# A change to a kernel

A Trainium2 kernel in raw Bass. Each change is traced through the code before it is run; then its result is given, and at the end why.

## The inputs

From the reference program:

~~~python
kernel_name = 'mk_xattn_seq_d1_seqx_r2_13e2b8'
_drawn_inputs = setup_inputs
def setup_inputs(seed: int=0):
    np.random.seed(seed)
    _w = jnp.asarray
    def _rec_inputs():
        import jax
        import jax.numpy as jnp
        _rk = jax.random.key(seed)
        x = -0.0002928 + 1 * jax.random.normal(jax.random.fold_in(_rk, 1), (8, 1024, 512), jnp.float32)
        _lenS = 1024 - jax.random.randint(jax.random.fold_in(_rk, 7), (8,), 0, max(1, 1024 // 4) + 1, jnp.int32)
        _lenS2 = 64 - jax.random.randint(jax.random.fold_in(_rk, 8), (8,), 0, max(1, 64 // 4) + 1, jnp.int32)
        _ctx_1024P = jax.random.normal(jax.random.fold_in(_rk, 11), (8, 16, 512), jnp.float32)
        _ctx_1024c = jax.random.dirichlet(jax.random.fold_in(_rk, 511), 0.3 * jnp.ones((16,), jnp.float32), (8, 64))
        _ctx_1024t = jnp.einsum('bsk,bkd->bsd', _ctx_1024c, _ctx_1024P)
        _ctx_1024t = _ctx_1024t * jax.lax.rsqrt(jnp.mean(jnp.square(_ctx_1024t)) + 1e-12) * 0.953939
        ctx_1024 = -1.39393e-06 + 0.999914 * (_ctx_1024t + 0.3 * jax.random.normal(jax.random.fold_in(_rk, 611), (8, 64, 512), jnp.float32))
        return (x, ctx_1024)
    x, ctx_1024 = _rec_inputs()
    def _L0_xattn_setup():
        import jax, jax.numpy as jnp
        import numpy as np
        D_MODEL = 512
        NUM_HEADS = 16
        D_K = D_MODEL // NUM_HEADS
        LN_EPS = 1e-05
        key = jax.random.key(seed)
        ks = jax.random.split(key, 9)
        B, S = (2, 1024)
        scale = 1.0 / np.sqrt(D_MODEL)
        return {'query': jax.random.normal(ks[0], (B, S, D_MODEL), jnp.float32), 'key': jax.random.normal(ks[1], (B, S, D_MODEL), jnp.float32), 'value': jax.random.normal(ks[2], (B, S, D_MODEL), jnp.float32), 'w_q': jax.random.normal(ks[3], (D_MODEL, D_MODEL), jnp.float32) * scale, 'w_k': jax.random.normal(ks[4], (D_MODEL, D_MODEL), jnp.float32) * scale, 'w_v': jax.random.normal(ks[5], (D_MODEL, D_MODEL), jnp.float32) * scale, 'w_o': jax.random.normal(ks[6], (D_MODEL, D_MODEL), jnp.float32) * scale, 'b_o': jnp.zeros((D_MODEL,), jnp.float32), 'ln_gamma': jnp.ones((D_MODEL,), jnp.float32), 'ln_beta': jnp.zeros((D_MODEL,), jnp.float32)}
    _L0_xattn_all = _L0_xattn_setup()
    _L0_xattn_in = {k: v for k, v in _L0_xattn_all.items() if k in ('w_q', 'w_k', 'w_v', 'w_o', 'b_o', 'ln_gamma', 'ln_beta')}
    del _L0_xattn_all
    return {'x': x, 'ctx_1024': ctx_1024, 'L0_xattn_w_q': _L0_xattn_in['w_q'], 'L0_xattn_w_k': _L0_xattn_in['w_k'], 'L0_xattn_w_v': _L0_xattn_in['w_v'], 'L0_xattn_w_o': _L0_xattn_in['w_o'], 'L0_xattn_b_o': _L0_xattn_in['b_o'], 'L0_xattn_ln_gamma': _L0_xattn_in['ln_gamma'], 'L0_xattn_ln_beta': _L0_xattn_in['ln_beta']}
def setup_inputs(seed=0):
    import zlib
    import numpy as np
    out = dict(_drawn_inputs(seed))
    spreads = {'L0_xattn_b_o': (0.0, 0.1),
     'L0_xattn_ln_gamma': (1.0, 0.2),
     'L0_xattn_ln_beta': (0.0, 0.1)}
    factors = {}
    for name, (base, spread) in spreads.items():
        noise = np.random.default_rng([zlib.crc32(name.encode()), seed]).standard_normal(out[name].shape)
        drawn = base * np.exp(spread * noise) if base else spread * noise
        out[name] = jnp.asarray(drawn.astype(out[name].dtype))
    for name, factor in factors.items():
        out[name] = (out[name] * factor).astype(out[name].dtype)
    return out
~~~

## The kernel

This version passes the check below. Parts that the changes do not touch are left out, as marked.

~~~python
from contextlib import ExitStack
import concourse.bass as bass
from concourse import mybir
def cross_attention_kernel(nc, xT, x, ctxT, wqT, wkT, wvT, woT, b_o, gamma, beta, out):
    fp32, fp32r = mybir.dt.float32, mybir.dt.float32r
    ALU, ACT, AX = mybir.AluOpType, mybir.ActivationFunctionType, mybir.AxisListType
    P = 128
    DM, ROWS = xT.shape
    CTX_ROWS = ctxT.shape[1]
    BATCHES, HEADS = 8, 16
    KEYS = CTX_ROWS // BATCHES
    DK = DM // HEADS
    KT = DM // P
    CHUNK = 512
    CHUNKS = ROWS // CHUNK
    G = KT
    SLOTS = CHUNKS * G
    TILES = ROWS // P
# ... lines 19 to 24 stand in the diff
    assert CHUNKS == 2 * BATCHES and 2 * KEYS == P and KT * P == DM and TILES == SLOTS and DK == 32
    def wait(eng, sem, value):
        if value > 0:
            eng.wait_ge(sem, value)
    xT_v = xT.rearrange("(k p) n -> k p n", p=P)
    ctxT_v, wqT_v, wkT_v, wvT_v, woT_v = (
        a.rearrange("(k p) n -> k p n", p=P) for a in (ctxT, wqT, wkT, wvT, woT))
    with ExitStack() as ctx:
        def sb(name, shape, dt, stack=ctx):
            return stack.enter_context(nc.sbuf_tensor(name, shape, dt))
        def sem(name):
            return ctx.enter_context(nc.semaphore(name))
        def tiled(names, dt, stack=ctx):
# ... lines 38 to 45 stand in the diff
        kbd_hi, kbd_lo = sb("kbd_hi", [P, 2, G, P], fp32r), sb("kbd_lo", [P, 2, G, P], fp32r)
        gamma_row, beta_row, bias_row = (sb(n, [P, DM], fp32) for n in ("gamma_row", "beta_row", "bias_row"))
        signs = sb("signs", [P, 2, KEYS], fp32)
        select = sb("select", [P, P], fp32r)
# ... lines 50 to 66 stand in the diff
            wk_lo, wk_hi, ctx_lo, ctx_hi = tiled(("wk_lo", "wk_hi", "ctx_lo", "ctx_hi"), fp32r, first)
        c_hi, c_lo = [None, None], [None, None]
        for odd in range(2):
            c_hi[odd] = sb(f"c_hi{odd}", [P, G, CHUNK], fp32r)
            c_lo[odd] = sb(f"c_lo{odd}", [P, G, CHUNK], fp32r)
        def ps(name, banks):
            return ctx.enter_context(nc.psum_tensor(name, [P, banks, 512], fp32))
        ps_s, ps_c, ps_q, ps_o = ps("ps_s", 4), ps("ps_c", 2), ps("ps_q", 1), ps("ps_o", 1)
        def out_bank(i):
            return (ps_q if i >= TILES - OUT_LAG and i % 2 else ps_o)[:, 0, :]
        ctx_loaded, wk_loaded, wv_loaded, wq_loaded, wo_loaded = (
# ... lines 78 to 84 stand in the diff
        select_filled = sem("select_filled")
        first_keys_hi_done, first_keys_lo_done = sem("first_keys_hi_done"), sem("first_keys_lo_done")
        keys_product, keys_hi_done, keys_lo_done = sem("keys_product"), sem("keys_hi_done"), sem("keys_lo_done")
        values_product, even_values_done, odd_values_done = (
            sem("values_product"), sem("even_values_done"), sem("odd_values_done"))
        kbd_filled = [sem(f"kbd_filled{s}") for s in range(2)]
        ctx_hi_done, wk_hi_done, wq_hi_done, wv_hi_done, wo_hi_done = (
            sem(f"{n}_hi_done") for n in ("ctx", "wk", "wq", "wv", "wo"))
        ctx_lo_done, wk_lo_done, wq_lo_done, wv_lo_done, wo_lo_done = (
            sem(f"{n}_lo_done") for n in ("ctx", "wk", "wq", "wv", "wo"))
        x_hi_done, x_lo_done = sem("x_hi_done"), sem("x_lo_done")
        q_product, q_hi_done, q_lo_done = sem("q_product"), sem("q_hi_done"), sem("q_lo_done")
        scores_done, turned_done, half_max_done = sem("scores_done"), sem("turned_done"), sem("half_max_done")
        upper_max_done, row_max_done, max_hi_done = sem("upper_max_done"), sem("row_max_done"), sem("max_hi_done")
        max_lo_done, max_turned_done, max_rows_filled = (
            sem("max_lo_done"), sem("max_turned_done"), sem("max_rows_filled"))
        first_halves_done = sem("first_halves_done")
        shifted_done, exp_done = sem("shifted_done"), sem("exp_done")
        c_product, log_sum_done, inverse_done, c_raw_done = (
            sem(n) for n in ("c_product", "log_sum_done", "inverse_done", "c_raw_done"))
        c_hi_done, c_lo_done = sem("c_hi_done"), sem("c_lo_done")
        o_product, z_done, stats_done, mean_var_done = (
            sem(n) for n in ("o_product", "z_done", "stats_done", "mean_var_done"))
        log_var_done, rstd_done, shift_done, normed_done, scaled_done, y_done = (
            sem(n) for n in ("log_var_done", "rstd_done", "shift_done", "normed_done", "scaled_done", "y_done"))
        last_scaled_done, last_y_done = sem("last_scaled_done"), sem("last_y_done")
# ... lines 111 to 121 left out
        def _(sp):
# ... lines 123 to 136 left out
            sp.wait_ge(consts_done, 1)
            for pair in range(2):
                for part in range(2):
                    for head in range(2):
                        row = 64 * pair + 8 * part + 4 * head + pair
                        sp.dma_start(select[row:row + 1, KEYS * head:KEYS * (head + 1)].bitcast(fp32),
                                     signs[0:1, part, :]).then_inc(select_filled, 16)
            for u in range(KT, SPLIT_AHEAD + 3):
                sp.wait_ge(x_lo_done, u - KT + 1)
# ... lines 146 to 194 stand in the diff
        def _(pe):
            def three_passes(dst, pairs, first=True, last=True):
                passes = [p for (l_hi, l_lo), (r_hi, r_lo) in pairs
                          for p in ((l_lo, r_hi), (l_hi, r_lo), (l_hi, r_hi))]
                for n, (lhs, rhs) in enumerate(passes):
                    mm = nc.tensor.matmul(dst, lhs, rhs, start=(first and n == 0),
                                          stop=(last and n == len(passes) - 1))
                return mm
# ... lines 203 to 205 left out
            for k in range(KT):
                pe.wait_ge(ctx_lo_done, k + 1)
                pe.wait_ge(wk_lo_done, k + 1)
                for g in range(G):
                    dims = slice(g * P, (g + 1) * P)
                    mm = three_passes(ps_s[:, g, :], [((wk_hi[:, k, dims], wk_lo[:, k, dims]),
                                                       (ctx_hi[:, k, :], ctx_lo[:, k, :]))],
                                      first=(k == 0), last=(k == KT - 1))
                    if k == KT - 1:
                        mm.then_inc(keys_product, 1)
            def project_queries(n):
                c, g = divmod(n, G)
                wait(pe, q_lo_done, n)
                if g == 0 and c > 0:
                    pe.wait_ge(x_lo_done, KT * (c + 1))
                for k in range(KT):
                    if n == 0:
                        pe.wait_ge(x_lo_done, k + 1)
                        pe.wait_ge(wq_lo_done, k + 1)
                    mm = three_passes(ps_q[:, 0, :], [
                        ((wq_hi[:, k, g * P:(g + 1) * P], wq_lo[:, k, g * P:(g + 1) * P]),
                         (x_hi[:, c % 2, k, :], x_lo[:, c % 2, k, :]))], first=(k == 0), last=(k == KT - 1))
                mm.then_inc(q_product, 1)
            def project_values(b2):
# ... lines 230 to 232 left out
                for k in range(KT):
                    if b2 == 0:
                        pe.wait_ge(wv_lo_done, k + 1)
                    mm = three_passes(ps_o[:, 0, :], [((ctx_hi[:, k, keys], ctx_lo[:, k, keys]),
                                                       (wv_hi[:, k, :], wv_lo[:, k, :]))],
                                      first=(k == 0), last=(k == KT - 1))
                mm.then_inc(values_product, 1)
            def score(n):
                b, g, s = n // PER_BATCH, n % G, n % 2
                wait(pe, q_lo_done, n + 1)
# ... lines 243 to 245 left out
                elif n % PER_BATCH == 0:
                    pe.wait_ge(kbd_filled[b % 2], 16 * 8 * ((b + 1) // 2))
                wait(pe, exp_done, n - 1)
# ... lines 249 to 255 stand in the diff
                if n == 0:
                    pe.wait_ge(select_filled, 16 * 8)
                pe.wait_ge(max_rows_filled, 64 * (n + 1))
                for pair in range(2):
                    rows = slice(64 * pair, 64 * (pair + 1))
                    mm = nc.tensor.matmul(ps_s[:, 2 * (n % 2) + pair, :], select[rows, :], max_rows[rows, :],
                                          start=False, stop=True, skip_group_check=True)
                mm.then_inc(shifted_done, 1)
            def combine_values(n):
                b, g = n // PER_BATCH, n % G
                pe.wait_ge(exp_done, n + 1)
                wait(pe, c_raw_done, n)
# ... lines 268 to 271 left out
                for what in range(2):
                    for pair in range(2):
                        for head in range(2):
                            rows, col = slice(64 * head, 64 * (head + 1)), 64 * (what ^ head) + 32 * pair
                            mm = nc.tensor.matmul(ps_c[col:col + DK, head, :],
# ... lines 277 to 283 stand in the diff
                elif i < TILES - OUT_LAG:
                    pe.wait_ge(z_done, i)
# ... lines 286 to 298 stand in the diff
                lower, upper = slice(0, 64), slice(64, 128)
                dims, tile = slice(g * P, (g + 1) * P), slice(t * P, (t + 1) * P)
                w, x_ = (wq_hi, wq_lo), (x_hi, x_lo)
                cx, wo = (c_hi[oc % 2], c_lo[oc % 2]), (wo_hi, wo_lo)
                def query(half, k, step):
                    l, r = ((1, 0), (0, 1), (0, 0))[step]
                    return nc.tensor.matmul(ps_q[:, 0, :], w[l][half, k, dims], x_[r][half, qc % 2, k, :],
# ... lines 306 to 312 left out
                if not second:
# ... lines 314 to 319 left out
                    for k in range(KT):
# ... lines 321 to 324 left out
                        for step in range(3):
                            query(lower, k, step)
                            mm = output(upper, k, step)
                    mm.then_inc(first_halves_done, 1)
                else:
                    pe.wait_ge(first_halves_done, i + 1)
                    for k in range(KT):
                        for step in range(3):
                            mm_q, mm_o = query(upper, k, step), output(lower, k, step)
                            if k == KT - 1 and step == 2:
# ... lines 335 to 368 stand in the diff
            nc.scalar.preload_act_table_set("natural_log_exp_and_others")
            def to_hi(dst, src):
                return nc.scalar.activation(dst, src, ACT.Copy)
            def split_hi(hi, raw, k, loaded, done, value=16):
                act.wait_ge(loaded[k], value)
                to_hi(hi[:, k, :], raw[:, k, :]).then_inc(done, 1)
            def split_x(u):
                c, k = divmod(u, KT)
                act.wait_ge(xT_loaded[k], 16 * (c + 1))
                if k == 0:
                    wait(act, q_product, KT * (c - 1))
                to_hi(x_hi[:, c % 2, k, :], xT_raw[:, k, :]).then_inc(x_hi_done, 1)
            def even_values(b2):
                act.wait_ge(values_product, b2 + 1)
                for head in range(2):
# ... lines 384 to 392 stand in the diff
                nc.scalar.activation(max_hl[:, 1, :], max_hl[:, 0, :].bitcast(fp32), ACT.Identity, scale=-1.0
                                     ).then_inc(max_hi_done, 1)
            def log_sums(n):
                act.wait_ge(c_product, n + 1)
                wait(act, c_raw_done, n)
                nc.scalar.activation(inverse[0:64, :], ps_c[64:128, 0, :], ACT.Ln)
                nc.scalar.activation(inverse[64:128, :], ps_c[0:64, 1, :], ACT.Ln).then_inc(log_sum_done, 1)
            def invert_sums(n):
                act.wait_ge(log_sum_done, n + 1)
                nc.scalar.activation(inverse[:, :], inverse[:, :], ACT.Exp, scale=-1.0).then_inc(inverse_done, 1)
            def context_to_hi(n):
                c, g = divmod(n, G)
                if n == 0:
                    act.wait_ge(keys_product, G)
                if n == G:
                    act.wait_ge(values_product, KT)
                if g == 0:
                    wait(act, o_product, G * (c - 1))
# ... lines 411 to 429 stand in the diff
                wait(act, c_product, n - 1)
                nc.scalar.activation(probs[:, n % 2, :, :], ps_s[:, 2 * (n % 2):2 * (n % 2) + 2, :], ACT.Exp,
                                     scale=SCALE).then_inc(exp_done, 1)
# ... lines 433 to 435 left out
            for k in range(KT):
                split_hi(wq_hi, wq_raw, k, wq_loaded, wq_hi_done)
            for u in range(KT):
                split_x(u)
            for g in range(G):
                act.wait_ge(keys_product, g + 1)
                to_hi(keys_hi[:, :, g, :], ps_s[:, g, :].rearrange("p (b k) -> p b k", k=KEYS)).then_inc(keys_hi_done, 1)
            act.wait_ge(keys_zeroed, 2)
            act.wait_ge(keys_hi_done, G)
            for j in range(4):
                to_hi(key_blocks(kbd_hi, 0, j), keys_hi[DK * j:DK * (j + 1), 0, :, :].bitcast(fp32)
                      ).then_inc(first_keys_hi_done, 1)
            queries_to_hi(0)
# ... lines 449 to 456 stand in the diff
                split_x(t + SPLIT_AHEAD)
# ... lines 458 to 513 stand in the diff
                return nc.vector.tensor_tensor(dst, whole, hi.bitcast(fp32), ALU.subtract)
            def split_lo(raw, hi, lo, k, hi_done, lo_done):
                dve.wait_ge(hi_done, k + 1)
                to_lo(lo[:, k, :], raw[:, k, :], hi[:, k, :]).then_inc(lo_done, 1)
            def odd_values(b2):
                dve.wait_ge(values_product, b2 + 1)
                for head in range(2):
                    nc.vector.tensor_copy(values[64 * head:64 * (head + 1), 2 * b2 + 1, :, :, :],
# ... lines 522 to 528 stand in the diff
                split_lo(ctx_raw, ctx_hi, ctx_lo, k, ctx_hi_done, ctx_lo_done)
                split_lo(wk_raw, wk_hi, wk_lo, k, wk_hi_done, wk_lo_done)
            for k in range(KT):
                split_lo(wq_raw, wq_hi, wq_lo, k, wq_hi_done, wq_lo_done)
            for k in range(KT):
                dve.wait_ge(x_hi_done, k + 1)
                to_lo(x_lo[:, 0, k, :], xT_raw[:, k, :], x_hi[:, 0, k, :]).then_inc(x_lo_done, 1)
# ... lines 536 to 544 left out
            def turn_scores(n):
                s = n % 2
                dve.wait_ge(scores_done, n + 1)
                nc.vector.transpose(turned[:, :], ps_s[:, 2 * s:2 * s + 2, :].rearrange("p b r -> p (b r)")
                                    ).then_inc(turned_done, 1)
            def half_maxima(n):
                dve.wait_ge(turned_done, n + 1)
                nc.vector.tensor_reduce(half_max[:, 0, :], turned[:, :].rearrange("p (b i) -> p b i", i=32),
                                        axis=AX.X, op=ALU.max).then_inc(half_max_done, 1)
            def fold_halves(n):
                dve.wait_ge(half_max_done, n + 1)
                if n == 0:
                    dve.wait_ge(consts_done, 1)
                for first in (0, 64):
                    nc.vector.tensor_reduce(half_max[first:first + 32, 1, :],
                                            half_max[first + 32:first + 64, 0, :].unsqueeze(2),
                                            axis=AX.X, op=ALU.max).then_inc(upper_max_done, 1)
                dve.wait_ge(upper_max_done, 2 * (n + 1))
                wait(dve, max_hi_done, n)
                nc.vector.tensor_reduce(max_hl[:, 0, :].bitcast(fp32), half_max[:, :, :].rearrange("p h b -> p b h"),
                                        axis=AX.X, op=ALU.max).then_inc(row_max_done, 1)
            def turn_max(n):
                dve.wait_ge(max_hi_done, n + 1)
                nc.vector.tensor_reduce(max_hl[:, 2, :].bitcast(fp32),
                                        max_hl[:, 0:2, :].bitcast(fp32).rearrange("p h b -> p b h"),
                                        axis=AX.X, op=ALU.add).then_inc(max_lo_done, 1)
                dve.wait_ge(max_lo_done, n + 1)
                wait(dve, max_rows_filled, 64 * n)
                nc.vector.transpose(max_turned[:, :, :].rearrange("p h b -> p (h b)"),
                                    max_hl[:, 1:3, :].bitcast(fp32).rearrange("p h b -> p (h b)")
                                    ).then_inc(max_turned_done, 1)
            def divide(n):
                dve.wait_ge(inverse_done, n + 1)
                wait(dve, c_lo_done, n)
                nc.vector.tensor_tensor(c_raw[0:64, :], ps_c[0:64, 0, :], inverse[0:64, :], ALU.mult)
# ... lines 580 to 646 stand in the diff
            nc.gpsimd.memset(signs[:, 0, :], 1.0)
            nc.gpsimd.memset(signs[:, 1, :], -1.0)
            nc.gpsimd.memset(half_max[:, 1, :], 0.0)
            nc.gpsimd.memset(max_rows[:, :].bitcast(fp32), 0.0)
            nc.gpsimd.memset(select[:, :].bitcast(fp32), 0.0).then_inc(consts_done, 1)
            nc.gpsimd.memset(ones[:, :], 1.0).then_inc(ones_done, 1)
            for k in range(KT):
                pool.wait_ge(wv_loaded[k], 16)
                nc.gpsimd.tensor_copy(wv_hi[:, k, :], wv_raw[:, k, :]).then_inc(wv_hi_done, 1)
# ... lines 656 to 658 left out
            def split_x(u):
                c, k = divmod(u, KT)
                pool.wait_ge(x_hi_done, u + 1)
                if u == KT:
                    pool.wait_ge(x_lo_done, KT)
                nc.gpsimd.tensor_tensor(x_lo[:, c % 2, k, :], xT_raw[:, k, :],
                                        x_hi[:, c % 2, k, :].bitcast(fp32), ALU.subtract).then_inc(x_lo_done, 1)
            def context_to_lo(n):
                c, g = divmod(n, G)
                pool.wait_ge(c_hi_done, n + 1)
                nc.gpsimd.tensor_tensor(c_lo[c % 2][:, g, :], c_raw[:, :], c_hi[c % 2][:, g, :].bitcast(fp32),
                                        ALU.subtract).then_inc(c_lo_done, 1)
# ... lines 671 to 683 stand in the diff
                s = i % 4
                if i == 0:
                    pool.wait_ge(gains_loaded, 32)
                pool.wait_ge(normed_done, i + 1)
                nc.gpsimd.tensor_tensor(y[:, s, :], y[:, s, :], gamma_row[:, :], ALU.mult).then_inc(scaled_done, 1)
                pool.wait_ge(scaled_done, i + 1)
                nc.gpsimd.tensor_tensor(y[:, s, :], y[:, s, :], beta_row[:, :], ALU.add).then_inc(y_done, 1)
            for u in range(KT, SPLIT_AHEAD):
                split_x(u)
            for t in range(OUT_LAG):
                split_x(t + SPLIT_AHEAD)
                if 3 <= t < 3 + KT:
                    k = t - 3
# ... lines 697 to 739 stand in the diff
    import concourse.bacc as bacc
    from concourse.bass_utils import run_bass_kernel_spmd
    x = np.asarray(x)
    rows = x.reshape(-1, x.shape[-1])
    ctx_rows = np.asarray(ctx_1024).reshape(-1, x.shape[-1])
    arrays = {"xT": rows.T, "x": rows, "ctxT": ctx_rows.T,
# ... lines 746 to 757 left out
~~~

## The check

Each version is built for the chip and then run in the instruction-level simulator with its race detector on. The run must end, and the outputs must be finite and agree with the reference within bounds. A version can fail by a data race, a semaphore race, a deadlock, NaN or inf, wrong values, a read of memory that it has not written, or a refusal by the build. The simulator fills memory that was never written with NaN and refuses most reads of bytes that still belong to an earlier tile.

## Change 1, to the kernel above

~~~diff
--- before.py
+++ after.py
@@ -19,6 +19,7 @@
     PER_BATCH = SLOTS // BATCHES
     OUT_LAG = 7
     SPLIT_AHEAD = 5
+    BY_DVE = 2
     WARM = 10
     SCALE = float(DK) ** -0.5
     EPS = 1e-5
@@ -38,8 +39,11 @@
             return [sb(name, [P, KT, DM], dt, stack) for name in names]
         with ExitStack() as raw:
             wq_raw, wo_raw, wv_raw = tiled(("wq_raw", "wo_raw", "wv_raw"), fp32, raw)
-        wq_lo, wo_lo, wv_lo = tiled(("wq_lo", "wo_lo", "wv_lo"), fp32r)
-        wq_hi, wo_hi, wv_hi = tiled(("wq_hi", "wo_hi", "wv_hi"), fp32r)
+        wq_lo, wo_lo = tiled(("wq_lo", "wo_lo"), fp32r)
+        with ExitStack() as first:
+            wv_lo, wv_hi = tiled(("wv_lo", "wv_hi"), fp32r, first)
+        z, y = (sb(n, [P, 4, DM], fp32) for n in ("z", "y"))
+        wq_hi, wo_hi = tiled(("wq_hi", "wo_hi"), fp32r)
         keys_hi, keys_lo = (sb(n, [P, BATCHES, G, KEYS], fp32r) for n in ("keys_hi", "keys_lo"))
         values = sb("values", [P, BATCHES, G, 2, DK], fp32)
         ones = sb("ones", [P, DK], fp32)
@@ -50,17 +54,17 @@
         eps_column = sb("eps_column", [P, 1], fp32)
         xT_raw = sb("xT_raw", [P, KT, CHUNK], fp32)
         x_hi, x_lo = sb("x_hi", [P, 2, KT, CHUNK], fp32r), sb("x_lo", [P, 2, KT, CHUNK], fp32r)
-        q_hi, q_lo = sb("q_hi", [P, CHUNK], fp32r), sb("q_lo", [P, CHUNK], fp32r)
+        q_hi, q_lo = sb("q_hi", [P, 2, CHUNK], fp32r), sb("q_lo", [P, 2, CHUNK], fp32r)
         turned = sb("turned", [P, 2 * CHUNK], fp32)
         half_max = sb("half_max", [P, 2, 32], fp32)
         max_hl, max_turned = sb("max_hl", [P, 3, 32], fp32r), sb("max_turned", [P, 2, 32], fp32)
         max_rows = sb("max_rows", [P, CHUNK], fp32r)
         probs = sb("probs", [P, 2, 2, CHUNK], fp32)
         inverse, c_raw = sb("inverse", [P, CHUNK], fp32), sb("c_raw", [P, CHUNK], fp32)
-        x_raw, z, y = sb("x_raw", [P, 2, DM], fp32), sb("z", [P, 2, DM], fp32), sb("y", [P, 4, DM], fp32)
-        stats = sb("stats", [P, 2, 6], fp32)
-        mean_var = sb("mean_var", [P, 2, 2], fp32)
-        log_var, rstd, shift = (sb(n, [P, 2], fp32) for n in ("log_var", "rstd", "shift"))
+        x_raw = sb("x_raw", [P, 4, DM], fp32)
+        stats = sb("stats", [P, 4, 6], fp32)
+        mean_var = sb("mean_var", [P, 4, 2], fp32)
+        log_var, rstd, shift = (sb(n, [P, 4], fp32) for n in ("log_var", "rstd", "shift"))
         with ExitStack() as raw:
             wk_raw, _, ctx_raw = tiled(("wk_raw", "wk_hi_place", "ctx_raw"), fp32, raw)
         with ExitStack() as first:
@@ -78,7 +82,7 @@
             [sem(f"{n}_loaded{k}") for k in range(KT)] for n in ("ctx", "wk", "wv", "wq", "wo"))
         bias_loaded, gains_loaded = sem("bias_loaded"), sem("gains_loaded")
         xT_loaded = [sem(f"xT_loaded{k}") for k in range(KT)]
-        x_loaded = [sem(f"x_loaded{s}") for s in range(2)]
+        x_loaded = [sem(f"x_loaded{s}") for s in range(4)]
         x_biased = sem("x_biased")
         y_stored = [sem(f"y_stored{s}") for s in range(4)]
         keys_zeroed, consts_done, ones_done = sem("keys_zeroed"), sem("consts_done"), sem("ones_done")
@@ -146,49 +150,64 @@
                 load_xT(u)
             sp.wait_ge(keys_zeroed, 2)
             sp.wait_ge(keys_lo_done, G)
-            def late_loads(t):
-                if 1 <= t <= KT:
-                    for head in range(2):
-                        sp.dma_start(wo_raw[64 * head:64 * (head + 1), t - 1, :],
-                                     woT_v[t - 1, :, :].rearrange("(p h d) n -> h p d n", p=2, h=2)[head, :, :, :]
-                                     ).then_inc(wo_loaded[t - 1], 16)
-                if t == 5:
-                    sp.dma_start(bias_row[:, :], b_o.partition_broadcast(P)).then_inc(bias_loaded, 16)
-                    for s in range(2):
-                        sp.dma_start(x_raw[:, s, :], x[s * P:(s + 1) * P, :]).then_inc(x_loaded[s], 16)
-                    for row, src in ((gamma_row, gamma), (beta_row, beta)):
-                        sp.dma_start(row[:, :], src.partition_broadcast(P)).then_inc(gains_loaded, 16)
-            for t in range(SLOTS + OUT_LAG + 2):
-                i = t - OUT_LAG + 1
-                if 2 <= i < TILES:
-                    sp.wait_ge(z_done, i - 1)
-                    sp.dma_start(x_raw[:, i % 2, :], x[P * i:P * (i + 1), :]).then_inc(x_loaded[i % 2], 16)
+            def load_x(i):
+                wait(sp, z_done, i - 3)
+                sp.dma_start(x_raw[:, i % 4, :], x[P * i:P * (i + 1), :]).then_inc(x_loaded[i % 4], 16)
+            def fill_max_rows(n):
+                sp.wait_ge(max_turned_done, n + 1)
+                wait(sp, shifted_done, n)
+                for pair in range(2):
+                    for part in range(2):
+                        row = 64 * pair + 8 * part
+                        sp.dma_start(max_rows[row:row + 8, :].bitcast(fp32).rearrange("p (b j) -> p b j", j=32),
+                                     max_turned[:, part, :]).then_inc(max_rows_filled, 16)
+            def load_ahead(t):
                 u = t + SPLIT_AHEAD + 3
                 if u < SLOTS:
                     sp.wait_ge(x_lo_done, u - KT + 1)
                     load_xT(u)
-                if t < SLOTS:
-                    sp.wait_ge(max_turned_done, t + 1)
-                    wait(sp, shifted_done, t)
-                    for pair in range(2):
-                        for part in range(2):
-                            row = 64 * pair + 8 * part
-                            sp.dma_start(max_rows[row:row + 8, :].bitcast(fp32).rearrange("p (b j) -> p b j", j=32),
-                                         max_turned[:, part, :]).then_inc(max_rows_filled, 16)
-                i = t - OUT_LAG - 2
-                if i >= 0:
-                    if i == TILES - 1:
-                        sp.wait_ge(last_y_done, 1)
-                    else:
-                        sp.wait_ge(y_done, i + 1)
-                    sp.dma_start(out[P * i:P * (i + 1), :], y[:, i % 4, :]).then_inc(y_stored[i % 4], 16)
-                late_loads(t)
+            def next_keys(t):
                 b, r = t // PER_BATCH + 1, t % PER_BATCH
                 if b < BATCHES and r < 4:
                     if r == 0:
                         wait(sp, scores_done, t)
                     for f in (2 * r, 2 * r + 1):
                         fill_keys(sp, b, f // 4, f % 4)
+            def store(i):
+                if i >= TILES - BY_DVE:
+                    sp.wait_ge(last_y_done, i - (TILES - BY_DVE) + 1)
+                else:
+                    sp.wait_ge(y_done, i + 1)
+                sp.dma_start(out[P * i:P * (i + 1), :], y[:, i % 4, :]).then_inc(y_stored[i % 4], 16)
+            for t in range(OUT_LAG):
+                fill_max_rows(t)
+                load_ahead(t)
+                if 1 <= t <= KT:
+                    for head in range(2):
+                        sp.dma_start(wo_raw[64 * head:64 * (head + 1), t - 1, :],
+                                     woT_v[t - 1, :, :].rearrange("(p h d) n -> h p d n", p=2, h=2)[head, :, :, :]
+                                     ).then_inc(wo_loaded[t - 1], 16)
+                if t == 1:
+                    sp.dma_start(bias_row[:, :], b_o.partition_broadcast(P)).then_inc(bias_loaded, 16)
+                if t in (2, 3):
+                    load_x(2 * t - 4)
+                    load_x(2 * t - 3)
+                if t == 5:
+                    for row, src in ((gamma_row, gamma), (beta_row, beta)):
+                        sp.dma_start(row[:, :], src.partition_broadcast(P)).then_inc(gains_loaded, 16)
+                next_keys(t)
+            load_ahead(OUT_LAG)
+            for t in range(OUT_LAG + 1, SLOTS + 1):
+                load_x(t - 4)
+                load_ahead(t)
+                if t >= OUT_LAG + 2:
+                    store(t - OUT_LAG - 2)
+                fill_max_rows(t - 1)
+                next_keys(t)
+            for i in range(SLOTS - OUT_LAG - 1, TILES):
+                if i + 5 < TILES:
+                    load_x(i + 5)
+                store(i)
             for s in range(4):
                 sp.wait_ge(y_stored[s], 16 * TILES // 4)
         @block.tensor
@@ -249,7 +268,7 @@
                 for step, (lhs, rhs) in enumerate(((kbd_lo, q_hi), (kbd_hi, q_lo), (kbd_hi, q_hi))):
                     for pair in range(2):
                         rows = slice(64 * pair, 64 * (pair + 1))
-                        mm = nc.tensor.matmul(ps_s[:, 2 * s + pair, :], lhs[rows, b % 2, g, :], rhs[rows, :],
+                        mm = nc.tensor.matmul(ps_s[:, 2 * s + pair, :], lhs[rows, b % 2, g, :], rhs[rows, s, :],
                                               start=(step == 0), stop=(step == 2))
                 mm.then_inc(scores_done, 1)
             def subtract_max(n):
@@ -277,7 +296,7 @@
                                                   ones[rows, :] if what else values[rows, b, g, pair, :],
                                                   probs[rows, n % 2, pair, :], start=True, stop=True)
                 mm.then_inc(c_product, 1)
-            def project_output(i):
+            def project_output(i, ks=range(KT)):
                 c, t = divmod(i, G)
                 if i == TILES - OUT_LAG:
                     pe.wait_ge(q_lo_done, SLOTS)
@@ -286,13 +305,13 @@
                 else:
                     pe.wait_ge(z_done, i - 1)
                 rows = slice(t * P, (t + 1) * P)
-                for k in range(KT):
-                    if t == 0:
-                        pe.wait_ge(c_lo_done, G * c + k + 1)
+                for k in ks:
+                    pe.wait_ge(c_lo_done, G * c + k + 1)
                     mm = three_passes(out_bank(i), [((c_hi[c % 2][:, k, rows], c_lo[c % 2][:, k, rows]),
                                                      (wo_hi[:, k, :], wo_lo[:, k, :]))],
                                       first=(k == 0), last=(k == KT - 1))
-                mm.then_inc(o_product, 1)
+                if k == KT - 1:
+                    mm.then_inc(o_product, 1)
             def project_both(n, i, second):
                 qc, g = divmod(n, G)
                 oc, t = divmod(i, G)
@@ -335,34 +354,37 @@
                                 mm_q.then_inc(q_product, 1)
                                 mm_o.then_inc(o_product, 1)
             project_queries(0)
-            for t in range(SLOTS - 1):
-                n, i = t + 1, t - OUT_LAG
-                if i >= 0:
-                    project_both(n, i, False)
-                    score(t)
-                    project_both(n, i, True)
-                    combine_values(t - 2)
-                    subtract_max(t - 1)
-                    continue
+            for t in range(OUT_LAG):
                 score(t)
-                project_queries(n)
-                if t >= 1:
+                project_queries(t + 1)
+                if 1 <= t < OUT_LAG - 1:
                     subtract_max(t - 1)
                 if 1 <= t <= KT:
                     project_values(t - 1)
                 if t >= 2:
                     combine_values(t - 2)
+            for t in range(OUT_LAG, SLOTS - 1):
+                project_both(t + 1, t - OUT_LAG, False)
+                subtract_max(t - 2)
+                project_both(t + 1, t - OUT_LAG, True)
+                score(t)
+                combine_values(t - 2)
             score(SLOTS - 1)
+            subtract_max(SLOTS - 3)
             project_output(56)
             combine_values(SLOTS - 3)
+            project_output(57)
             subtract_max(SLOTS - 2)
-            project_output(57)
             project_output(58)
+            combine_values(SLOTS - 2)
             subtract_max(SLOTS - 1)
-            combine_values(SLOTS - 2)
             project_output(59)
             combine_values(SLOTS - 1)
-            for i in (60, 61, 62, 63):
+            for i in (60, 61):
+                project_output(i, range(KT - 1))
+            for i in (60, 61):
+                project_output(i, (KT - 1,))
+            for i in (62, 63):
                 project_output(i)
         @block.scalar
         def _(act):
@@ -384,9 +406,9 @@
                     to_hi(values[64 * head:64 * (head + 1), 2 * b2, :, :, :], projected_values(0, head)
                           ).then_inc(even_values_done, 1)
             def queries_to_hi(n):
-                wait(act, scores_done, n)
+                wait(act, scores_done, n - 1)
                 act.wait_ge(q_product, n + 1)
-                to_hi(q_hi[:, :], ps_q[:, 0, :]).then_inc(q_hi_done, 1)
+                to_hi(q_hi[:, n % 2, :], ps_q[:, 0, :]).then_inc(q_hi_done, 1)
             def negate_max(n):
                 act.wait_ge(row_max_done, n + 1)
                 wait(act, max_turned_done, n)
@@ -411,19 +433,19 @@
                 act.wait_ge(c_raw_done, n + 1)
                 to_hi(c_hi[c % 2][:, g, :], c_raw[:, :]).then_inc(c_hi_done, 1)
             def invert_deviation(i):
-                s = i % 2
+                s = i % 4
                 act.wait_ge(mean_var_done, i + 1)
-                wait(act, shift_done, i - 1)
+                wait(act, normed_done, min(i - 3, TILES - BY_DVE))
                 nc.scalar.activation(log_var[:, s:s + 1], mean_var[:, s, 1:2], ACT.Ln, bias=eps_column[:, :]
                                      ).then_inc(log_var_done, 1)
                 act.wait_ge(log_var_done, i + 1)
                 nc.scalar.activation(rstd[:, s:s + 1], log_var[:, s:s + 1], ACT.Exp, scale=-0.5
                                      ).then_inc(rstd_done, 1)
             def normalise(i):
-                s = i % 2
+                s = i % 4
                 act.wait_ge(shift_done, i + 1)
-                wait(act, y_stored[i % 4], 16 * (i // 4))
-                nc.scalar.activation(y[:, i % 4, :], z[:, s, :], ACT.Identity, bias=shift[:, s:s + 1],
+                wait(act, y_stored[s], 16 * (i // 4))
+                nc.scalar.activation(y[:, s, :], z[:, s, :], ACT.Identity, bias=shift[:, s:s + 1],
                                      scale=rstd[:, s:s + 1]).then_inc(normed_done, 1)
             def exponentiate(n):
                 act.wait_ge(shifted_done, n + 1)
@@ -449,8 +471,6 @@
             for u in range(KT, SPLIT_AHEAD):
                 split_x(u)
             for t in range(OUT_LAG):
-                if t >= 1:
-                    negate_max(t - 1)
                 if t >= 3:
                     log_sums(t - 3)
                     invert_sums(t - 3)
@@ -458,56 +478,59 @@
                 if 3 <= t < 3 + KT:
                     split_hi(wo_hi, wo_raw, t - 3, wo_loaded, wo_hi_done, 32)
                 queries_to_hi(t + 1)
-                if t >= 1:
+                negate_max(t)
+                if 1 <= t < OUT_LAG - 1:
                     exponentiate(t - 1)
+                if 1 <= t <= KT:
+                    even_values(t - 1)
                 if t >= 3:
                     context_to_hi(t - 3)
-                if 1 <= t <= KT:
-                    even_values(t - 1)
             for t in range(OUT_LAG, SLOTS - 1):
                 i = t - OUT_LAG - 1
+                if i >= 1:
+                    normalise(i - 1)
                 log_sums(t - 3)
-                negate_max(t - 1)
                 invert_sums(t - 3)
+                if t + SPLIT_AHEAD < SLOTS:
+                    split_x(t + SPLIT_AHEAD)
+                exponentiate(t - 2)
+                if i >= 0:
+                    negate_max(t - 1)
+                context_to_hi(t - 3)
                 if i >= 0:
                     invert_deviation(i)
-                if t + SPLIT_AHEAD < SLOTS:
-                    split_x(t + SPLIT_AHEAD)
-                context_to_hi(t - 3)
-                if i >= 0:
-                    normalise(i)
                 queries_to_hi(t + 1)
-                exponentiate(t - 1)
+            normalise(54)
             log_sums(SLOTS - 4)
+            invert_sums(SLOTS - 4)
+            exponentiate(SLOTS - 3)
+            context_to_hi(SLOTS - 4)
             negate_max(SLOTS - 2)
-            invert_sums(SLOTS - 4)
             invert_deviation(55)
-            context_to_hi(SLOTS - 4)
-            normalise(55)
             log_sums(SLOTS - 3)
             invert_sums(SLOTS - 3)
+            normalise(55)
             exponentiate(SLOTS - 2)
             negate_max(SLOTS - 1)
             context_to_hi(SLOTS - 3)
             invert_deviation(56)
             exponentiate(SLOTS - 1)
+            log_sums(SLOTS - 2)
+            invert_sums(SLOTS - 2)
             normalise(56)
             invert_deviation(57)
-            log_sums(SLOTS - 2)
-            invert_sums(SLOTS - 2)
+            context_to_hi(SLOTS - 2)
             normalise(57)
-            invert_deviation(58)
-            context_to_hi(SLOTS - 2)
-            normalise(58)
             log_sums(SLOTS - 1)
             invert_sums(SLOTS - 1)
-            invert_deviation(59)
+            invert_deviation(58)
             context_to_hi(SLOTS - 1)
-            normalise(59)
-            for i in (60, 61, 62):
+            normalise(58)
+            for i in (59, 60, 61):
                 invert_deviation(i)
                 normalise(i)
-            invert_deviation(63)
+            for i in (62, 63):
+                invert_deviation(i)
         @block.vector
         def _(dve):
             def to_lo(dst, whole, hi):
@@ -522,7 +545,7 @@
                                           projected_values(1, head)).then_inc(odd_values_done, 1)
             def queries_to_lo(n):
                 dve.wait_ge(q_hi_done, n + 1)
-                to_lo(q_lo[:, :], ps_q[:, 0, :], q_hi[:, :]).then_inc(q_lo_done, 1)
+                to_lo(q_lo[:, n % 2, :], ps_q[:, 0, :], q_hi[:, n % 2, :]).then_inc(q_lo_done, 1)
             for t in (kbd_hi, kbd_lo):
                 nc.vector.memset(t[:, :, :, :].bitcast(fp32), 0.0).then_inc(keys_zeroed, 1)
             for k in range(KT):
@@ -580,67 +603,78 @@
                 nc.vector.tensor_tensor(c_raw[64:128, :], ps_c[64:128, 1, :], inverse[64:128, :], ALU.mult
                                         ).then_inc(c_raw_done, 1)
             def add_residual(i):
-                s = i % 2
+                s = i % 4
                 dve.wait_ge(o_product, i + 1)
                 dve.wait_ge(x_biased, i + 1)
-                wait(dve, normed_done, i - 1)
+                wait(dve, normed_done, i - 3)
                 nc.vector.tensor_tensor(z[:, s, :], out_bank(i), x_raw[:, s, :], ALU.add).then_inc(z_done, 1)
             def statistics(i):
                 dve.wait_ge(z_done, i + 1)
-                nc.vector.bn_stats(stats[:, i % 2, :], z[:, i % 2, :]).then_inc(stats_done, 1)
+                nc.vector.bn_stats(stats[:, i % 4, :], z[:, i % 4, :]).then_inc(stats_done, 1)
                 dve.wait_ge(stats_done, i + 1)
-                wait(dve, shift_done, i - 1)
-                nc.vector.bn_aggr(mean_var[:, i % 2, :], stats[:, i % 2, :]).then_inc(mean_var_done, 1)
+                wait(dve, shift_done, i - 3)
+                nc.vector.bn_aggr(mean_var[:, i % 4, :], stats[:, i % 4, :]).then_inc(mean_var_done, 1)
+            def finish(i):
+                s = i % 4
+                dve.wait_ge(mean_var_done, i + 1)
+                wait(dve, y_stored[s], 16 * (i // 4))
+                nc.vector.scalar_tensor_tensor(out=y[:, s, :], in0=z[:, s, :], scalar=mean_var[:, s, 0:1],
+                                               in1=gamma_row[:, :], op0=ALU.subtract, op1=ALU.mult
+                                               ).then_inc(last_scaled_done, 1)
+                dve.wait_ge(rstd_done, i + 1)
+                dve.wait_ge(last_scaled_done, i - (TILES - BY_DVE) + 1)
+                nc.vector.scalar_tensor_tensor(out=y[:, s, :], in0=y[:, s, :], scalar=rstd[:, s:s + 1],
+                                               in1=beta_row[:, :], op0=ALU.mult, op1=ALU.add).then_inc(last_y_done, 1)
             for t in range(OUT_LAG):
-                if t >= 1:
-                    turn_max(t - 1)
                 turn_scores(t)
                 half_maxima(t)
                 fold_halves(t)
+                queries_to_lo(t + 1)
+                turn_max(t)
                 if t >= 3:
                     divide(t - 3)
-                queries_to_lo(t + 1)
                 if 1 <= t <= KT:
                     odd_values(t - 1)
             for t in range(OUT_LAG, SLOTS - 1):
                 i = t - OUT_LAG
-                turn_max(t - 1)
+                if i >= 1:
+                    turn_scores(t - 1)
+                    half_maxima(t - 1)
                 divide(t - 3)
-                turn_scores(t)
-                half_maxima(t)
+                if i >= 1:
+                    fold_halves(t - 1)
+                    statistics(i - 1)
+                    turn_max(t - 1)
                 add_residual(i)
                 queries_to_lo(t + 1)
-                fold_halves(t)
-                statistics(i)
+            turn_scores(SLOTS - 2)
+            half_maxima(SLOTS - 2)
+            divide(SLOTS - 4)
+            fold_halves(SLOTS - 2)
+            statistics(55)
             turn_max(SLOTS - 2)
-            divide(SLOTS - 4)
+            add_residual(56)
             turn_scores(SLOTS - 1)
-            add_residual(56)
             half_maxima(SLOTS - 1)
             fold_halves(SLOTS - 1)
+            add_residual(57)
             turn_max(SLOTS - 1)
             divide(SLOTS - 3)
             statistics(56)
-            for i in (57, 58):
-                add_residual(i)
-                statistics(i)
+            add_residual(58)
+            statistics(57)
             divide(SLOTS - 2)
+            statistics(58)
             add_residual(59)
             statistics(59)
             divide(SLOTS - 1)
-            for i in (60, 61, 62, 63):
+            for i in (60, 61):
                 add_residual(i)
                 statistics(i)
-            i, s = TILES - 1, (TILES - 1) % 2
-            dve.wait_ge(mean_var_done, i + 1)
-            wait(dve, y_stored[i % 4], 16 * (i // 4))
-            nc.vector.scalar_tensor_tensor(out=y[:, i % 4, :], in0=z[:, s, :], scalar=mean_var[:, s, 0:1],
-                                           in1=gamma_row[:, :], op0=ALU.subtract, op1=ALU.mult
-                                           ).then_inc(last_scaled_done, 1)
-            dve.wait_ge(rstd_done, i + 1)
-            dve.wait_ge(last_scaled_done, 1)
-            nc.vector.scalar_tensor_tensor(out=y[:, i % 4, :], in0=y[:, i % 4, :], scalar=rstd[:, s:s + 1],
-                                           in1=beta_row[:, :], op0=ALU.mult, op1=ALU.add).then_inc(last_y_done, 1)
+            for i in (62, 63):
+                add_residual(i)
+                statistics(i)
+                finish(i)
         @block.gpsimd
         def _(pool):
             nc.gpsimd.memset(eps_column[:, :], EPS)
@@ -671,13 +705,13 @@
             def add_bias(i):
                 if i == 0:
                     pool.wait_ge(bias_loaded, 16)
-                pool.wait_ge(x_loaded[i % 2], 16 * (i // 2 + 1))
-                nc.gpsimd.tensor_tensor(x_raw[:, i % 2, :], x_raw[:, i % 2, :], bias_row[:, :], ALU.add
+                pool.wait_ge(x_loaded[i % 4], 16 * (i // 4 + 1))
+                nc.gpsimd.tensor_tensor(x_raw[:, i % 4, :], x_raw[:, i % 4, :], bias_row[:, :], ALU.add
                                         ).then_inc(x_biased, 1)
             def shift_mean(i):
-                s = i % 2
+                s = i % 4
                 pool.wait_ge(rstd_done, i + 1)
-                wait(pool, normed_done, i - 1)
+                wait(pool, normed_done, i - 3)
                 nc.gpsimd.tensor_scalar(shift[:, s:s + 1], mean_var[:, s, 0:1], rstd[:, s:s + 1], -1.0,
                                         ALU.mult, ALU.mult).then_inc(shift_done, 1)
             def scale(i):
@@ -697,43 +731,43 @@
                     pool.wait_ge(wo_hi_done, k + 1)
                     nc.gpsimd.tensor_tensor(wo_lo[:, k, :], wo_raw[:, k, :],
                                             wo_hi[:, k, :].bitcast(fp32), ALU.subtract).then_inc(wo_lo_done, 1)
+                if t >= 5:
+                    add_bias(t - 5)
                 if t >= 3:
                     context_to_lo(t - 3)
-            add_bias(0)
             for t in range(OUT_LAG, SLOTS - 1):
-                i = t - OUT_LAG
+                i = t - OUT_LAG - 1
                 if i >= 1:
-                    shift_mean(i - 1)
+                    scale(i - 1)
                 if t + SPLIT_AHEAD < SLOTS:
                     split_x(t + SPLIT_AHEAD)
+                add_bias(i + 3)
                 context_to_lo(t - 3)
-                if i >= 1:
-                    scale(i - 1)
-                add_bias(i + 1)
+                if i >= 0:
+                    shift_mean(i)
+            scale(54)
+            add_bias(57)
+            add_bias(58)
+            context_to_lo(SLOTS - 4)
             shift_mean(55)
-            context_to_lo(SLOTS - 4)
+            add_bias(59)
             scale(55)
-            add_bias(57)
+            add_bias(60)
             context_to_lo(SLOTS - 3)
             shift_mean(56)
+            add_bias(61)
             scale(56)
-            add_bias(58)
             shift_mean(57)
+            context_to_lo(SLOTS - 2)
+            add_bias(62)
             scale(57)
-            add_bias(59)
             shift_mean(58)
-            context_to_lo(SLOTS - 2)
+            context_to_lo(SLOTS - 1)
+            add_bias(63)
             scale(58)
-            add_bias(60)
-            shift_mean(59)
-            context_to_lo(SLOTS - 1)
-            scale(59)
-            add_bias(61)
-            for i in (60, 61, 62):
+            for i in (59, 60, 61):
                 shift_mean(i)
                 scale(i)
-                if i < 62:
-                    add_bias(i + 2)
 def kernel(x, ctx_1024, L0_xattn_w_q, L0_xattn_w_k, L0_xattn_w_v, L0_xattn_w_o, L0_xattn_b_o,
            L0_xattn_ln_gamma, L0_xattn_ln_beta):
     import numpy as np
~~~

### Trace

1. Hunks in order.
 - `BY_DVE = 2` is new.
 - Weights: `wv_lo, wv_hi` move into an ExitStack `first` that closes, and `z, y` ([P,4,DM] each) are allocated at that place.
 - `q_hi, q_lo` get 2 slots; `x_raw`, `stats`, `mean_var`, `log_var`, `rstd`, `shift` get 4; `x_loaded` gets 4 semaphores.
 - SP: loads, `fill_max_rows`, `next_keys` and `store` are reordered.
 - PE: `score` uses `q[.., s, :]`; `project_output(i, ks)` is new; the steady loop becomes both / subtract_max(t-2) / both / score(t) / combine(t-2).
 - ACT, DVE and Pool orders change, and `finish(i)` covers tiles 62 and 63.

2. Space. One [P,4,512] fp32 tile is 8192 B per partition. `wv_lo, wv_hi` take 16384 B, and `z, y` take exactly the same 16384 B. The old z (4096) and y (8192) go away from the later place: -12288. Growth: q +4096, x_raw +4096, stats +48, small columns under 64 B. The net is a decrease of about 4 KiB, so space is no concern.

3. Overlay of z and y on wv. z lies on wv_lo, y on wv_hi. The last reader of wv is `project_values(3)`, at PE t=4. The first z write is `add_residual(0)` at DVE t=7, after `o_product >= 1`. PE increments o_product in `project_both(8, 0, True)`, after project_values in PE order, and DVE has waited on `values_product` 4 in `odd_values(3)`. The writes of wv_lo precede project_values, which waits `wv_lo_done`. The y write follows `shift_done`, which follows z. Are `wv_raw` and the raw aliases involved? `wq_raw, wo_raw, wv_raw` lie at the start, and `wq_lo, wo_lo` plus `first` take the same three places: wv_lo on wv_raw's place, and then wv_hi is at the fourth.

4. Raw places in detail. Order inside `raw`: wq_raw at 0, wo_raw at 8K, wv_raw at 16K. After: wq_lo 0, wo_lo 8K, wv_lo 16K, wv_hi 24K, matching the old layout for wv_lo. The old wv_hi place was 40K; old wq_hi was at 24K. Nothing else aliases those. z lies on wv_raw/wv_lo, y on wv_hi. wo_lo is on wo_raw as before.

5. q double buffering. `queries_to_hi(n)` writes slot n%2 and waits `scores_done >= n-1`, so score(n-2) is complete. `queries_to_lo(n)` waits q_hi_done n+1. `project_queries(n)` waits q_lo_done n before overwriting ps_q. Score(n) waits q_lo_done n+1. Each slot is closed by these lines.

6. PE steady order. At t=7: both(8,0), subtract_max(5), both, score(7), combine(5). In the prologue subtract_max runs for t in 1..5, giving 0..4; the loop gives 5..60; the tail 61, 62, 63. Complete. Combine: prologue 0..4, loop 5..60, tail 61, 62, 63. Complete.
 - Score(t) writes banks 2(t%2) and +1, waiting `exp_done >= t-1`, meaning exp(t-2) is done. Exp(t-2) needs subtract_max(t-2), issued just before at the same t in the loop.
 - At t=7 subtract_max(5) is issued before score(7). At t=6 in the prologue score(6) waits exp_done 5: exp(4) needs subtract_max(4), issued at t=5. Fine.

7. `has_written` of the score banks. subtract_max accumulates with `start=False` onto banks that score(n) started. Score(n+1) uses the other pair. Score(n+2) comes after subtract_max(n). Intact.

8. Max chain. `fill_max_rows(n)` waits `max_turned_done n+1` and `shifted_done n`. PE subtract_max(n) waits `max_rows_filled` 64(n+1). shifted n means subtract_max(n-1) is done. DVE turn_max(n) waits max_rows_filled 64n before overwriting max_turned. ACT negate_max(n) waits row_max_done n+1 and max_turned_done n. Each closes.

9. Counts of the max chain. DVE turn_scores: prologue 0..6; at t=7 i=0 none; loop t=8..62 gives 7..61; then 62, 63. turn_max follows the same counts. ACT negate: prologue 0..6, then loop i = t-8 >= 0 gives 7..61, then 62, 63. SP fills: prologue 0..6, loop t=8..64 gives 7..63. All 64.

10. Engine order at a steady t, for a deadlock.
 - PE(t): both(t+1, t-7) first half waits q_lo_done t+1 at its start (queries t), and the output bank wait z_done i, where i = t-7 (z of i-1).
 - DVE(t-1) ends with add_residual(t-8), queries_to_lo(t). ACT(t-1) ends with queries_to_hi(t). These need q_product t+1 from PE(t-1) second half, and o_product t-7 likewise. Fine.
 - ACT queries_to_hi(t) waits scores_done t-1: score(t-2), issued at PE(t-2). Fine.
 - PE(t) subtract_max(t-2) needs fill(t-2), at SP trip t-1, which needs turn_max(t-2), at DVE trip t-1, which needs score(t-2). Fine.
 - SP trip t-1 first does load_x(t-5), waiting z_done (t-5)-3 = t-8, so z(t-9), at DVE t-2. Then load_ahead(t-1) waits x_lo_done t-1+8-4+1 = t+4: splits up to u = t+3, done by Pool at trip t-2. Then store(t-10) waits y_done t-9: scale(t-10). Pool scale(i-1) at trip τ covers τ-9, so τ = t-1. scale(t-10) is first in Pool(t-1), needing normed(t-10), first in ACT(t-1): normalise(τ-9). It needs shift(t-10), at Pool(t-2) end, needing rstd at ACT(t-2), needing statistics(i) with i = t-10 at DVE(t-2). Fine.

11. Boundary t=7 and t=8. PE(7) subtract_max(5) needs fill(5) at SP prologue t=5. DVE prologue t=6: turn_scores(6) needs score(6). ACT t=7: exponentiate(5) needs shifted 6. ACT prologue exponentiate for t 1..5 gives 0..4; the loop gives 5..60; then 61, 62, 63. SP: after fill(6), load_ahead(6), load_ahead(7), then trip 8: load_x(4) waits z_done 1. add_residual(0) is at DVE(7), needing x_biased 1 from Pool t=5. Fine.
 - fill(6) waits shifted_done 6, which is subtract_max(5) at PE(7). That needs fill(5), already issued. PE(7)'s first part waits q_lo_done 7 = queries(6), done at DVE t=5. wo_lo is at Pool t=3..6, which needs ACT split and SP loads t=1..4. Fine.

12. Prologue cross waits. ACT t: log_sums(t-3), then queries_to_hi(t+1), then negate_max(t), exponentiate(t-1), even_values(t-1). PE t: score(t), project_queries(t+1), subtract_max(t-1), project_values(t-1). DVE t: scores, queries_to_lo(t+1), turn_max(t), divide(t-3), odd_values(t-1). Divide(t-3) needs inverse from ACT at t and c_product from PE(t-1). queries_to_hi(t+1) waits scores_done t: score(t-1). fold_halves(t) waits max_hi_done t: negate(t-1). Project_values waits on z-free ps_o by its left-out lines; the previous values are drained at the prior t. No cycle.
 - ACT context_to_hi(4) waits `values_product >= 4`: project_values(3) at PE t=4, while context_to_hi(4) runs at t=7. c_hi(odd) overlays ctx tiles. Fine.

13. Key blocks. `next_keys(t)` in SP trip t refills slot (b+1)%2, where b = t//8, guarded at r=0 by `scores_done >= t`, i.e. all scores of batch b-1. In trip t=8 score(7) is at PE(7), before. Prologue t=0: b=1 fills slot 1, wait(0) skipped. Trip 7 is missing: r=7, not below 4, so nothing is lost. Trip 64: b=9, no fill. Score(8) waits 16·8·1 on slot 1: four trips × 2 fills, each presumably one DMA of 16, total 128. Good. The fill at trip t=8 follows fill_max_rows(7), which needs score(7). No cycle.

14. x_raw with 4 slots. load_x(i) waits z_done i-3, so add_residual(i-4) has finished. load_x counts: 0..3, 4..60 for t=8..64, then loop i=56..63 gives 61, 62, 63. add_bias(i) waits x_loaded[i%4] 16(i//4+1). Two loads on one semaphore: with one add_bias per tile, load_x(i) follows z_done of i-4, which followed x_biased, which followed the full count. No shared flight. Pool add_bias: prologue t=5,6 gives 0,1; loop i+3 = t-5 gives 2..57 for t=7..62. But the tail then calls `add_bias(57)`, a count to check.

15. Correction: at t=62, i = 62-8 = 54, and i+3 = 57; at t=7, i=-1, giving 2. SLOTS-1 = 63, so range(7, 63) includes t=62 only if SLOTS is 64. CHUNKS = 2·8 = 16 and G = 4, so SLOTS = 64 and t=62 is indeed the last trip. The passing code had `add_bias(0)`, then `add_bias(i + 1)` with i = t-7, giving 1..56, and a tail from 57. The new loop ends at 57 and the tail again starts at 57. Tile 57 gets two bias additions and the total is 2 + 56 + 7 = 65.

16. Consequence for tile 57. `x_biased` reaches 58 on the loop's add_bias(57). DVE `add_residual(57)` waits `x_biased >= 58`, `o_product >= 58` and `normed_done >= 54`, then reads `x_raw[:, 1, :]`. The second add_bias(57) reads and writes that slot and raises the count to 59. Does another chain order it before the read? The next Pool signal passed on to PE or DVE is context_to_lo(60), giving `c_lo_done` 61. project_output(56) and (57) have c=14 and wait at most 60; divide(60) waits 60; divide(61), waiting 61, comes after add_residual(57). Nothing orders the pair. Its x_loaded wait, 16·15, is already met, so it does not hang.

17. Later tiles. `add_residual(63)` waits `x_biased >= 64`, now met by add_bias(62). add_bias(63) comes later on Pool, and divide(63) waits only `c_lo_done` 63, from context_to_lo(62), ahead of add_bias(62). The read of `x_raw[:, 3, :]` is unordered with that write.

18. Other tail counts. normalise: loop to 53, tail 54..61. invert_deviation: loop to 54, tail 55..63. shift_mean 55..61 and scale 54..61 in the tail. statistics: loop to 54, tail 55..63. finish(62), finish(63) wait rstd_done 63 and 64 and last_scaled_done 1 and 2. `normed_done` tops at 62, and `min(i - 3, 62)` is reachable. These agree. In project_output(60) and (61) with split ks, out_bank gives ps_o and ps_q, so the open groups lie in different banks.

19. Forecast. The duplicated `add_bias(57)` is certain on every schedule. It shifts every later `x_biased` count, leaving the Pool write of slot 1 and the DVE read of it unordered, and the same for tile 63. The race detector should report this before the final comparison, where a doubled bias (spread 0.1) in tile 57 would give wrong values.

Verdict before the run: it fails with a data race (chance of passing: 4 in 100).

### Result

The version deadlocked.

~~~text
DeadlockException: Deadlock detected!
simulate(): machine quiescent with 23 timeline(s) still parked — deadlock:
  Core 0: ACT waits for PE, PE waits for ACT.
  Core 0: ACT is stuck at I-7314 (EventSemaphore, just before kernel.py:453): shifted_done (Sem174)
~~~

## Trying a fix

ACT stops at a wait on `shifted_done`, which only `exponentiate` makes; the message prints no count. In the PE tail `score(SLOTS - 1)` precedes `subtract_max(SLOTS - 3)`. `score(63)` waits for `exp_done` 62, so for `exponentiate(61)`. That waits for `shifted_done` 62, which `subtract_max(61)` raises after `score(63)` on PE: a cycle. The steady loop issues `subtract_max(t - 2)` before `score(t)`; the tail's added line breaks that order. The repair must issue `subtract_max(61)` first; loosening the `exp_done` wait would expose live score banks. The other printed `score` calls keep the order. The separate fault of steps 15 to 17 also needs mending: the tail's `add_bias(57)` repeats the loop's last call, and dropping it restores 64 additions.

~~~diff
--- before.py
+++ after.py
@@ -370,6 +370,6 @@
                 score(t)
                 combine_values(t - 2)
+            subtract_max(SLOTS - 3)
             score(SLOTS - 1)
-            subtract_max(SLOTS - 3)
             project_output(56)
             combine_values(SLOTS - 3)
@@ -747,5 +747,4 @@
                     shift_mean(i)
             scale(54)
-            add_bias(57)
             add_bias(58)
             context_to_lo(SLOTS - 4)
~~~

`subtract_max(61)` needs only the fill of SP trip 62, whose maxima come from `score(61)`, so it can run before `score(63)`; `exponentiate(61)` then frees the score banks. The Pool calls now cover tiles 0 to 63 once, so `x_biased` 58 and 64 again mean tiles 57 and 63. Space is unchanged. The traced tail orders of PE, ACT, DVE, Pool and SP close without a cycle. The remaining risk is a race that the early stop hid, or a wait in left-out lines. Chance of passing: 88 in 100.

The patched version passed the check.

The run confirms that the reordered version passes; it was not run on a chip. The patch cures the cycle. "Which only `exponentiate` makes" holds for ACT alone: SP has `wait(sp, shifted_done, n)`. The `add_bias(57)` hunk was not tested alone.

## Why change 1 failed

The rule comes from the code's own waits: `score(n)` reuses the banks of two scores back, so `subtract_max(n - 2)` must stand ahead of it on PE, which runs its waits in program order.

The passing kernel had the same wait. Its loop ran `subtract_max(t - 1)` at t = 62, so this order held before the tail began. A chip would hang too (not run), since the Trainium skill's page on debugging hangs lists an unsatisfiable set of semaphore waits as a cause.

The trace in hindsight. Step 6 went wrong. It checked the `exp_done` wait only in the loop and at t = 6 and 7, and gave the tail no more than "the tail 61, 62, 63. Complete", a count and not an order. Step 7 is false in the tail for the same reason: it says that score(n+2) comes after subtract_max(n), but `score(63)` stood before `subtract_max(61)`, which uses the same pair of banks. Step 18 again compared the tail's counts and not the order of PE's waits. Step 11 is off by one: by step 10's rule (the line in `project_both` is left out), PE(7) waits for `q_lo_done` 8, so for `queries_to_lo(7)` at DVE t = 6; that wait closes no cycle either.

The race of step 16 is real by the printed waits but was not shown by the failing run: `add_residual(57)` follows `turn_scores(SLOTS - 1)` on DVE, which needs `score(63)`. The patched version drops the duplicate `add_bias(57)`, so it lacks that fault.

Step 17's conclusion is false, though its counts hold. `add_residual(63)` also waits `normed_done` at 60, hence `normalise(59)` and `shift_mean(59)`, which stands after `add_bias(63)` on Pool; both cover all 128 partitions, so each core finishes the bias first. Step 19 therefore wrongly included tile 63 and ranked a race above a hang met earlier.

To carry over. When a software-pipelined loop changes the lag between two stages on one engine, walk the hand-written tail in issue order and check each wait against the increments issued before it. Matching totals do not exclude a cycle.
